# A change to a kernel

A Trainium2 kernel in raw Bass for eight cores. Each change is traced through the code before it is run; then its result is given, and at the end why.

## The inputs

From the reference program:

~~~python
kernel_name = 'mk_vit_tower_cls_d1_tok_img768_r4_4e0fca'
~~~

The reference program's inputs, by name, type and shape, before any split over the cores:

~~~text
x: float32 [64, 224, 224, 3]
cls_tok: float32 [1, 1, 192]
L0_tok_W: float32 [192, 768]
L0_tok_b: float32 [192]
L0_tok_cls_token: float32 [1, 1, 192]
L0_tok_pos_embed: float32 [1, 197, 192]
L0_attn_W_attn: float32 [192, 576]
L0_attn_b_attn: float32 [576]
L0_attn_W_proj: float32 [192, 192]
L0_attn_b_proj: float32 [192]
L0_ffn_phi: float32 [64, 16, 192]
L0_ffn_ln_g: float32 [64, 192]
L0_ffn_ln_b: float32 [64, 192]
L0_ffn_w1: float32 [64, 192, 384]
L0_ffn_b1: float32 [64, 384]
L0_ffn_w2: float32 [64, 384, 192]
L0_ffn_b2: float32 [64, 192]
~~~

## The kernel

This version passes the check below. Parts that the changes do not touch are left out, as marked.

~~~python
from contextlib import ExitStack
import concourse.bass as bass
from concourse import mybir
F32 = mybir.dt.float32
F32R = mybir.dt.float32r
ALU = mybir.AluOpType
ACT = mybir.ActivationFunctionType
AX = mybir.AxisListType
def vit_tower(
    nc: bass.Bass,
    xT_in: bass.AP,
    cls_tok: bass.AP,
# ... lines 13 to 30 left out
):
    B, _, KC, NPATCH = xT_in.shape
    EMB = WT_in.shape[2]
    TOK = NPATCH + 2
    TT = TOK // 2
# ... lines 36 to 38 left out
    HG = 4
    GROUPS = HEADS // HG
    FC = 96
    NX = 2 * w1_in.shape[0]
    SJ = phiT_in.shape[2]
    SLOTS = 128 * SJ
# ... lines 45 to 55 left out
    YW = EMB + 1
# ... lines 57 to 60 left out
    with ctx:
        def sb(name, shape, dtype=F32):
            return ctx.enter_context(nc.sbuf_tensor(name, shape, dtype))
        def sbp(phase, name, shape, dtype=F32):
            return phase.enter_context(nc.sbuf_tensor(name, shape, dtype))
        def sem(name):
            return ctx.enter_context(nc.semaphore(name))
        def wait_past(eng, signal, value):
            if value > 0:
                eng.wait_ge(signal, value)
        ctx.enter_context(nc.allow_non_contiguous_dma(reason="rows of a token's features or of a patch"))
        ct_d = nc.dram_tensor("combine_scratch", (B, 128, SJ * TOK), F32, kind="Internal").ap()
        ps = ctx.enter_context(nc.psum_tensor("ps", [128, 8, 512], F32))
        ident = sb("ident", [128, 128])
        minus_half = sb("minus_half", [128, 32])
        eps_ln = sb("eps_ln", [128, 8])
        spare = sb("spare", [128, 1])
        gT = sb("gT", [128, 3, PAIRS])
        bT = sb("bT", [128, 3, PAIRS])
        b1T = sb("b1T", [128, HC, NX])
        ew1 = [sb("ew1_0", [128, 3, HID])]
        early = [sb(f"early{u}", [128, max(KC * TOK, 3 * HID, 2 * HC * EMB)]) for u in range(3)]
        h2_all = sb("h2_all", [TT, B, 2, EMB])
# ... lines 84 to 92 stand in the diff
        tok_diag = sb("tok_diag", [TT, 2, TT])
        phase_a = ExitStack()
# ... lines 95 to 100 left out
        phiT = sbp(phase_a, "phiT", [FC, 2, SJ, 128])
# ... lines 102 to 117 left out
        xn1T = sbp(phase_a, "xn1T", [FC + 1, 2, TOK])
        qk_twice = sbp(phase_a, "qk_twice", [128, 2, GROUPS, TOK])
        q_high = sbp(phase_a, "q_high", [128, GROUPS, TOK], F32R)
        qT = sbp(phase_a, "qT", [128, GROUPS, TOK], F32R)
        k_high = sbp(phase_a, "k_high", [128, GROUPS, HG, TOK], F32R)
        k_rest = sbp(phase_a, "k_rest", [128, GROUPS, HG, TOK], F32R)
# ... lines 124 to 126 left out
        PT = sbp(phase_a, "PT", [TT, 3, HEADS, TT])
        den = sbp(phase_a, "den", [128, GROUPS, TOK])
        onT = sbp(phase_a, "onT", [128, GROUPS, TOK])
        st2 = sbp(phase_a, "st2", [TT, 2, 6])
        mv2 = sbp(phase_a, "mv2", [TT, 2, 2])
# ... lines 132 to 137 stand in the diff
        slot_max = sbp(phase_a, "slot_max", [128, SJ])
        E = sbp(phase_a, "E", [TT, 2, SLOTS])
        rz = sbp(phase_a, "rz", [128, SJ])
# ... lines 141 to 174 left out
        def load_x(eng, i):
            eng.dma_start(xT[i % 2][:, :, 2:TOK], xT_in[i]).then_inc(x_loaded[i % 2], 16)
# ... lines 177 to 199 left out
        def setup_pool(pool):
            pool.memset(ident[:, :], 0.0).then_inc(pool_set, 1)
# ... lines 202 to 220 left out
        def setup_dve(dve):
# ... lines 222 to 231 left out
            dve.tensor_reduce(parity[:, :], ident[:, :].rearrange("p (s u r) -> p s u r", s=4, u=2)[:, :, 1, :],
                              AX.XY, ALU.add).then_inc(parity_ready, 1)
# ... lines 234 to 237 left out
        def setup_norms_dve(dve):
# ... lines 239 to 243 left out
            for c in range(2):
                dve.tensor_reduce(phisum[:, c, :], phisq[:, c, :, :].rearrange("f j (p n) -> f p j n", p=NPX),
                                  AX.XY, ALU.add).then_inc(phisum_ready, 1)
# ... lines 247 to 293 left out
        LT_copied = sem("LT_copied")
        smax_ready = sem("smax_ready")
        tpart_ready = sem("tpart_ready")
# ... lines 297 to 300 left out
        tbc_copied = sem("tbc_copied")
        U_ready = sem("U_ready")
        CT_ready = sem("CT_ready")
        Td_first_ready = sem("Td_first_ready")
        Td_ready = sem("Td_ready")
        TdT_ready = sem("TdT_ready")
        E_ready = sem("E_ready")
        CT_stored = sem("CT_stored")
        Xs_ready = sem("Xs_ready")
# ... lines 310 to 320 stand in the diff
        class pe_att:
            @staticmethod
            def embed(pe, i, t):
# ... lines 324 to 329 left out
                for k in range(KC):
                    mm = pe.matmul(ps[0:TT, 3, t * EMB:(t + 1) * EMB], xT[i % 2][:, k, t * TT:(t + 1) * TT],
                                   WT[:, k, :], start=(k == 0), stop=(k == KC - 1))
                if t == 1:
                    mm.then_inc(Z_ready, 1)
            @staticmethod
            def turn(pe, i, src, bank, ready, done):
# ... lines 337 to 339 left out
                for t in range(2):
                    for c in range(2):
                        mm = pe.transpose(ps[0:FC, bank, c * TOK + t * TT:c * TOK + (t + 1) * TT],
                                          src[:, t, c * FC:(c + 1) * FC], ident[0:TT, 0:TT])
                mm.then_inc(done, 1)
            @staticmethod
            def qk(pe, i, j):
# ... lines 347 to 351 left out
                for c in range(2):
                    n = FC + 1 - c
                    mm = pe.matmul(ps[:, j, 0:TOK], wqk[0:n, c, j, :], xn1T[0:n, c, :], start=(c == 0), stop=(c == 1))
                mm.then_inc(qk_ready, 1)
            @staticmethod
            def v(pe, i):
                if i == 0:
                    pe.wait_ge(wv_loaded, 32)
                for t in range(2):
                    for c in range(2):
                        n = FC + 1 - c
                        mm = pe.matmul(ps[0:TT, 4, t * EMB:(t + 1) * EMB], xn1T[0:n, c, t * TT:(t + 1) * TT],
                                       wv[0:n, c, :], start=(c == 0), stop=(c == 1))
                mm.then_inc(v_ready, 1)
            @staticmethod
            def scores(pe, i, j):
# ... lines 368 to 376 left out
                for k, keys in enumerate((k_high, k_rest)):
                    for g in range(0, HG, 2):
                        mm = pe.matmul(ps[0:TT, 1 + g // 2, :].rearrange("p (g t) -> p g t", g=2)[:, :, 0:TOK],
                                       qT[:, j, TT:TOK], keys[:, j, g:g + 2, :], start=(k == 0), stop=(k == 1))
                mm.then_inc(S_ready, 1)
            @staticmethod
            def probs_turn(pe, i, j):
# ... lines 384 to 388 left out
                for c in range(3):
                    for g in range(HG):
                        mm = pe.transpose(ps[0:TT, c, g * TT:(g + 1) * TT],
                                          S[:, HG * j + g, c * TT:(c + 1) * TT], ident[0:TT, 0:TT])
                mm.then_inc(PT_ready, 1)
            @staticmethod
            def weigh(pe, i, part, embedded):
                pe.wait_ge(PT_copied, i * GROUPS + 2 + part)
                pe.wait_ge(v_copied, i + 1)
# ... lines 398 to 407 stand in the diff
                    for g in range(HG):
                        mm = pe.matmul(o[32 * g:32 * (g + 1), 1, :], vaug[:, 1, HG * j + g, :], PT[:, 2, HG * j + g, :],
                                       start=False, stop=True)
                mm.then_inc(O_ready, 1)
            @staticmethod
            def proj(pe, i):
# ... lines 414 to 416 left out
                for t in range(2):
                    for j in range(GROUPS):
                        mm = pe.matmul(ps[0:TT, 3, t * EMB:(t + 1) * EMB], onT[:, j, t * TT:(t + 1) * TT],
                                       wproj[:, j, :], start=(j == 0), stop=(j == GROUPS - 1))
                mm.then_inc(proj_ready, 1)
        class act_att:
            @staticmethod
            def turn(act, i, dst, bank, ready, done):
                act.wait_ge(ready, i + 1)
                act.activation(dst[0:FC, :, :], ps[0:FC, bank, 0:2 * TOK].rearrange("p (c t) -> p c t", c=2),
                               ACT.Copy).then_inc(done, 1)
            @staticmethod
            def qk(act, i):
# ... lines 430 to 436 left out
                for g in range(HG):
                    act.activation(head_keys(k_high, g), qk_twice[32 * g:32 * (g + 1), 1, :, :],
                                   ACT.Copy).then_inc(k_high_ready, 1)
            @staticmethod
            def v(act, i):
# ... lines 442 to 445 left out
                act.activation(vaug[:, :, :, 0:HS],
                               ps[0:TT, 4, 0:2 * EMB].rearrange("p (t n r) -> p t n r", t=2, r=HS),
                               ACT.Copy).then_inc(v_copied, 1)
# ... lines 449 to 457 left out
            def probs_turn(act, i, j):
# ... lines 459 to 461 left out
                act.activation(PT[:, :, HG * j:HG * (j + 1), :].rearrange("p c g t -> p c (g t)"),
                               ps[0:TT, 0:3, 0:HG * TT],
                               ACT.Copy).then_inc(PT_copied, 1)
# ... lines 465 to 474 left out
        class dve_att:
# ... lines 476 to 493 left out
            def spread(dve, i, part):
                first, second = ([u * HS + r % HS for r in range(2 * HS)] for u in range(2))
                if part == 0:
                    dve.wait_ge(qk_ready, i * GROUPS + 2)
                    for j, rows_ in ((0, first), (1, second)):
                        dve.stream_shuffle(qk_twice[:, :, j, :], ps[:, 0:2, 0:TOK], rows_)
                else:
                    dve.wait_ge(qk_ready, i * GROUPS + 3)
                    for qk, rows_ in ((0, first), (1, second)):
                        m = dve.stream_shuffle(qk_twice[:, qk, 2, :], ps[:, 2, 0:TOK], rows_)
                    m.then_inc(qk_spread, 1)
# ... lines 505 to 519 left out
            def softmax(dve, i, j):
# ... lines 521 to 526 left out
                dve.scalar_tensor_tensor(out=s[:, :, 0:TT],
                                         in0=ps[0:TT, 0, 0:HG * TE].rearrange("p (g t) -> p g t", g=HG)[:, :, 0:TT],
                                         scalar=-SCALE, in1=mask[:, 0:TT].unsqueeze(1).broadcast_to([TT, HG, TT]),
                                         op0=ALU.mult, op1=ALU.add).then_inc(S_masked, 1)
                dve.scalar_tensor_tensor(out=s[:, :, TT:],
                                         in0=ps[0:TT, 1:3, :].rearrange("p b (g t) -> p (b g) t", g=2)[:, :, 0:TOK],
                                         scalar=-SCALE, in1=mask[:, TT:].unsqueeze(1).broadcast_to([TT, HG, TOK]),
                                         op0=ALU.mult, op1=ALU.add).then_inc(S_masked, 1)
                dve.wait_ge(S_masked, 2 * n)
                for t in range(2):
                    m = dve.tensor_reduce(mn[:, t, HG * j:HG * (j + 1)], s[:, :, t * TT:(2 * t + 1) * TT], AX.X,
                                          ALU.min)
                m.then_inc(mn_ready, 1)
            @staticmethod
# ... lines 541 to 547 stand in the diff
                dve.reciprocal(den[:, js, :], den[:, js, :]).then_inc(rden_ready, 1)
                dve.wait_ge(rden_ready, n)
                wait_past(dve, proj_ready, i)
                dve.tensor_tensor(onT[:, js, :], o, den[:, js, :], ALU.mult).then_inc(onT_ready, 1)
            @staticmethod
            def resid(dve, i):
                dve.wait_ge(proj_ready, i + 1)
                dve.wait_ge(hb_ready, i + 1)
                dve.tensor_tensor(h2_all[:, i, :, :], ps[0:TT, 3, 0:2 * EMB].rearrange("p (t e) -> p t e", t=2),
# ... lines 557 to 559 left out
            def norm2(dve, i):
                dve.wait_ge(rs2_ready, i + 1)
                wait_past(dve, Xs_ready, (i - 1) * 4)
# ... lines 563 to 567 left out
        def pool_k(pool, i):
            wait_past(pool, S_ready, i * GROUPS)
            pool.wait_ge(qk_spread, i + 1)
            for g in range(POOL_HEADS):
                pool.wait_ge(k_high_ready, i * HG + g + 1)
                pool.tensor_tensor(head_keys(k_rest, g), qk_twice[32 * g:32 * (g + 1), 1, :, :],
                                   head_keys(k_high, g), ALU.subtract).then_inc(k_split_pool, 1)
# ... lines 575 to 581 left out
        def logits_bank(i, k):
            return k if i == B - 1 else (6, 7, 5, 4)[k]
        def tokmax_bank(i):
            return 7 if i == B - 1 else 4 if i == B - 2 else 5
        class pe_moe:
            @staticmethod
            def logits(pe, i, k):
                if k == 0:
# ... lines 590 to 592 left out
                    if i < B - 1:
                        wait_past(pe, xs_ready, i * 4)
                if k == 3:
                    pe.wait_ge(v_copied, min(i + 2, B))
                for j in (2 * k, 2 * k + 1):
                    for c in range(2):
                        mm = pe.matmul(ps[:, logits_bank(i, k), (j % 2) * TOK:(j % 2 + 1) * TOK], phiT[:, c, j, :],
                                       xn2T[:, c, :], start=(c == 0), stop=(c == 1))
                mm.then_inc(LT_ready, 1)
            @staticmethod
            def tokmax_turn(pe, i):
                pe.wait_ge(tpart_ready, i + 1)
                for t in range(2):
                    mm = pe.transpose(ps[0:TT, tokmax_bank(i), t * 128:(t + 1) * 128], tok_part[:, t * TT:(t + 1) * TT],
                                      ident[:, :])
                mm.then_inc(tpartT_ready, 1)
            @staticmethod
            def tokmax_spread(pe, i):
                pe.wait_ge(tdiag_ready, i + 1)
                for t in range(2):
                    mm = pe.matmul(ps[:, tokmax_bank(i), 256 + t * TT:256 + (t + 1) * TT], ones[:, :], tok_diag[:, t, :],
                                   start=True, stop=True)
                mm.then_inc(tbc_ready, 1)
            @staticmethod
            def shifted_turn(pe, i, embedded):
                pe.wait_ge(Td_first_ready, i + 1)
                pe.wait_ge(Td_ready, 2 * (i + 1))
                pe.wait_ge(LT_copied, (i + 1) * 4)
                pe.wait_ge(xn1T_copied, embedded)
# ... lines 622 to 634 stand in the diff
                        mm = pe.matmul(ps[:, 6 + k % 2, (j % 2) * (EMB + 1):(j % 2 + 1) * (EMB + 1)],
                                       E[:, t, j * 128:(j + 1) * 128], xn2(i)[:, t, :],
                                       start=(t == 0), stop=(t == 1))
                mm.then_inc(Xs_ready, 1)
        class act_moe:
            @staticmethod
# ... lines 641 to 649 stand in the diff
                wait_past(act, U_ready, i)
                act.activation(tok_bc[:, :], ps[:, tokmax_bank(i), 256:256 + TOK], ACT.Copy).then_inc(tbc_copied, 1)
# ... lines 652 to 658 stand in the diff
                for t in range(2):
# ... lines 660 to 665 stand in the diff
                o = seg(6 + k % 2, EMB + 1)
                for u in range(2):
                    j = 2 * k + u
                    wait_past(act, ein_loaded[j], i * 16)
                    x_ = act.activation(xs[:, j, :], o[:, u, 0:EMB], ACT.Copy, scale=rz[:, j:j + 1])
                x_.then_inc(xs_ready, 1)
        SLOT_PARTS = (slice(0, SJ // 2), slice(SJ // 2, 3 * SJ // 4), slice(3 * SJ // 4, SJ))
        class dve_moe:
            @staticmethod
# ... lines 675 to 694 stand in the diff
                dve.wait_ge(tpartT_ready, i + 1)
                dve.tensor_reduce(tok_max[:, :], ps[0:TT, tokmax_bank(i), 0:256].rearrange("p (t n) -> p t n", t=2), AX.X,
                                  ALU.max).then_inc(tmax_ready, 1)
                dve.wait_ge(tmax_ready, i + 1)
                for t in range(2):
                    d = dve.tensor_scalar(tok_diag[:, t, :], ident[0:TT, 0:TT], tok_max[:, t:t + 1], None,
                                          ALU.mult)
                d.then_inc(tdiag_ready, 1)
            @staticmethod
            def dispatch(dve, i, k):
                n = i * 4 + k + 1
                dve.wait_ge(Xs_ready, n)
                dve.reciprocal(rz[:, 2 * k:2 * k + 2], seg(6 + k % 2, EMB + 1)[:, :, EMB]).then_inc(rz_ready, 1)
        PE_ORDER = ["a.s0", "n.spread", "n.x3", "e.embed0", "a.s1", "e.embed1", "m.turn2", "a.s2", "m.l0", "a.p0",
                    "m.l1", "a.p1", "m.l2", "m.l3", "a.p2", "e.turn1", "a.w0", "m.dturn", "e.q0", "e.q1", "e.q2",
                    "a.w1", "m.x0", "m.x1", "a.proj", "m.tokmax", "e.v", "m.x2"]
        ACT_ORDER = ["n.spread", "a.s0", "n.x3", "m.turn2", "m.before", "a.s1", "m.l0", "a.p0", "a.s2", "m.l1",
                     "a.p1", "m.l2", "m.l3", "e.turn1", "a.p2", "m.dturn", "e.qk", "m.x0", "m.x1", "e.v", "m.x2"]
        DVE_ORDER = ["a.s0", "n.x3", "m.norm2", "a.s1", "a.s2", "e.embed", "e.norm1", "m.slot0", "m.slot1",
# ... lines 714 to 729 stand in the diff
                    run_pe(pe, i + 1, "m", ["m" + s[1:]])
                if s[0] == "n" and i >= 2:
                    run_pe(pe, i - 1, "m", ["m" + s[1:]])
                if s[0] not in parts:
# ... lines 734 to 747 stand in the diff
                    keep_busy(pe, 7, 6)
                if s == "a.p2" and i == 0:
                    keep_busy(pe, 7, 8)
                if s in ("e.embed0", "e.embed1"):
                    pe_att.embed(pe, i + 1, int(s[7]))
                elif s == "e.turn1":
                    wait_past(pe, LT_copied, 4 * (i - 1) + 3)
                    pe_att.turn(pe, i + 1, xn1, 5, xn1_ready, xn1T_ready)
                elif s in ("e.q0", "e.q1", "e.q2"):
                    pe_att.qk(pe, i + 1, int(s[3]))
                elif s == "e.v":
                    pe_att.v(pe, i + 1)
                elif s in ("a.s0", "a.s1", "a.s2"):
# ... lines 761 to 763 left out
                elif s in ("a.w0", "a.w1"):
                    pe_att.weigh(pe, i, int(s[3]), min(i + 2, B))
                elif s == "a.proj":
                    pe_att.proj(pe, i)
                elif s == "m.turn2":
                    if i < B:
                        wait_past(pe, tbc_copied, i - 1)
                    pe_att.turn(pe, i - 1, xn2(i - 1), 5, xn2_ready, xn2T_ready)
                elif s[:3] == "m.l":
                    pe_moe.logits(pe, i - 1, int(s[3]))
                elif s == "m.tokmax":
                    pe_moe.tokmax_turn(pe, i - 1)
                elif s == "m.spread":
# ... lines 777 to 782 stand in the diff
            for s in order:
                if s[0] == "z":
# ... lines 785 to 787 left out
                if s[0] not in parts:
# ... lines 789 to 792 left out
                elif s == "e.qk":
                    act_att.qk(act, i + 1)
                elif s == "e.v":
# ... lines 796 to 798 left out
                elif s in ("a.p0", "a.p1", "a.p2"):
                    act_att.probs_turn(act, i, int(s[3]))
                elif s == "m.turn2":
                    wait_past(act, LT_ready, (i - 1) * 4)
                    act_att.turn(act, i - 1, xn2T, 5, xn2T_ready, xn2T_copied)
                elif s[:3] == "m.l":
                    act_moe.logits(act, i - 1, int(s[3]))
                elif s == "m.spread":
                    act_moe.spread(act, i - 1)
                elif s[:3] == "m.x":
                    act_moe.rows(act, i - 1, int(s[3]))
                elif s == "m.before":
                    if i >= 2:
# ... lines 812 to 817 stand in the diff
                    run_dve(dve, i + 1, "m", ["m" + s[1:]])
                if s[0] == "n" and i >= 2:
                    run_dve(dve, i - 1, "m", ["m" + s[1:]])
                if s[0] not in parts:
# ... lines 822 to 828 left out
                elif s == "e.norm1":
                    dve_att.norm1(dve, i + 1)
                elif s in ("e.spread0", "e.spread1"):
                    dve_att.spread(dve, i + 1, int(s[8]))
                elif s == "e.k":
                    dve_att.k(dve, i + 1)
                elif s in ("a.s0", "a.s1", "a.s2"):
                    dve_att.softmax(dve, i, int(s[3]))
                elif s in ("a.weigh0", "a.weigh1"):
                    dve_att.weigh(dve, i, int(s[7]))
                elif s == "a.proj":
                    dve_att.resid(dve, i)
                elif s == "m.norm2":
                    dve_att.norm2(dve, i - 1)
                elif s in ("m.slot0", "m.slot1", "m.slot2"):
                    dve_moe.slotmax(dve, i - 1, int(s[6]))
                elif s == "m.tokpart":
# ... lines 846 to 851 stand in the diff
                    dve_moe.dispatch(dve, i - 1, int(s[3]))
# ... lines 853 to 868 stand in the diff
            if "e" in parts:
                pool_rstd(pool, i + 1, mv1, ve1, rs1, mv1_ready, ve1_ready, rs1_ready, xn1_ready)
            if "m" in parts:
                pool_shift(pool, i - 1)
            if "e" in parts:
                if i == -1:
                    pool.wait_ge(keys_cleared, 2)
                pool_k(pool, i + 1)
            if "a" in parts:
                pool_rstd(pool, i, mv2, ve2, rs2, mv2_ready, ve2_ready, rs2_ready, xn2_ready)
            if "e" in parts:
                wait_past(pool, h2_ready, i + 1)
# ... lines 881 to 887 stand in the diff
            for j in (2 * k, 2 * k + 1):
                sp.dma_start(ein[j][i:128:B, 0:GE * EMB], xs[:, j, :]
# ... lines 890 to 896 stand in the diff
                setup_phi(eng)
            run(eng, 0, "ae")
# ... lines 899 to 905 left out
        BATCHES = [range(0, 2), range(2, GE)] + [range(j * GE, (j + 1) * GE) for j in range(1, SJ)]
        ew1 += [sb(f"ew1_{u}", [128, 3, HID]) for u in range(2, NW1)]
        ew2 += [sb(f"ew2_{u}", [128, 2, HC, EMB]) for u in range(2, NW2)]
        gelu_first = sb("gelu_first", [128, 1])
        est = sb("est", [128, NX, 6])
        emv = sb("emv", [128, NX, 2])
        eve = sb("eve", [128, NX])
        ers = sb("ers", [128, NX])
# ... lines 914 to 920 stand in the diff
        est_ready = sem("est_ready")
        emv_ready = sem("emv_ready")
# ... lines 923 to 930 left out
        Y_copied = sem("Y_copied")
# ... lines 932 to 948 left out
        def store_outputs(sp, p):
            sp.wait_ge(Y_copied, p + 1)
# ... lines 951 to 955 left out
        class pe_expert:
            @staticmethod
            def turn(pe, p):
# ... lines 959 to 961 left out
                for c in range(3):
                    mm = pe.transpose(ps[:, turn_bank(p), c * 128:(c + 1) * 128],
                                      ein[2 * p // GE][:, e * EMB + c * 128:e * EMB + (c + 1) * 128], ident[:, :])
                mm.then_inc(eh_turned, 1)
            @staticmethod
            def hidden(pe, p):
# ... lines 968 to 971 left out
                for u in range(2):
                    if (p, u) == (0, 1):
                        pe_expert.turn(pe, 1)
                    for m in range(HC):
                        pe.matmul(ps[:, hidden_bank(p, u), m * 128:(m + 1) * 128], w[:, 2 * u, m * 128:(m + 1) * 128],
                                  x[:, 2 * u, :], start=(m == 0), stop=False)
                for m in range(HC):
                    for u in range(2):
                        half = slice(u * REST, (u + 1) * REST)
                        mm = pe.matmul(ps[:, hidden_bank(p, u), m * 128:(m + 1) * 128],
                                       w[half, 1, m * 128:(m + 1) * 128], x[half, 1, :],
                                       start=False, stop=(m == HC - 1))
# ... lines 984 to 990 stand in the diff
                wait_past(pe, Y_copied, p - 1)
                for u in range(2):
                    for c in range(HC):
                        mm = pe.matmul(ps[:, out_bank(p), u * EMB:(u + 1) * EMB], hid[p % 2][:, u, c, :],
                                       ew2[p % NW2][:, u, c, :], start=(c == 0), stop=(c == HC - 1))
                mm.then_inc(Y_ready, 1)
        class act_expert:
            @staticmethod
            def hidden(act, p):
                act.wait_ge(H_ready, p + 1)
                wait_past(act, Y_ready, p - 1)
                for u in range(2):
                    for m in range(HC):
                        g = act.activation(hid[p % 2][:, u, m, :], ps[:, hidden_bank(p, u), m * 128:(m + 1) * 128],
                                           ACT.Gelu, bias=b1T[:, m, 2 * p + u:2 * p + u + 1])
                g.then_inc(hid_ready, 1)
        class dve_expert:
# ... lines 1008 to 1025 left out
            def turned(dve, p):
                if p == 0:
                    dve.wait_ge(cols_loaded, 3 * 16)
                dve.wait_ge(eh_turned, p + 1)
                wait_past(dve, H_ready, p - NT + 1)
                for c in range(3):
                    e = dve.tensor_scalar(ehT[p % NT][:, c, :], ps[:, turn_bank(p), c * 128:(c + 1) * 128],
                                          gT[:, c, p:p + 1], bT[:, c, p:p + 1], ALU.mult, ALU.add)
                e.then_inc(ehT_ready, 1)
            @staticmethod
            def outputs(dve, p):
                dve.wait_ge(Y_ready, p + 1)
                wait_past(dve, ys_moved[p % NY], p // NY * 32)
                dve.tensor_copy(ys[p % NY][:, :, :].rearrange("q u e -> q (u e)"),
                                ps[:, out_bank(p), 0:2 * EMB]).then_inc(Y_copied, 1)
# ... lines 1041 to 1044 left out
            def bias(dve, j):
# ... lines 1046 to 1049 left out
                dve.tensor_tensor(cys[j][:, :, 0:EMB], cys[j][:, :, 0:EMB],
                                  b2q[:, j, :].unsqueeze(1).broadcast_to([128, B, EMB]), ALU.add).then_inc(biased, 1)
# ... lines 1052 to 1057 left out
        def combine_pe(pe, i, js):
            for t in range(2):
                for j in js:
                    if t == 0:
                        pe.wait_ge(biased, j + 1)
                    mm = pe.matmul(ps[0:TT, combine_bank(i) + t, 0:YW], CT_all[i][:, j, t * TT:(t + 1) * TT],
                                   cys[j][:, i, :], start=(j == 0), stop=(j == SJ - 1))
            if js.stop == SJ:
                mm.then_inc(comb_ready, 1)
# ... lines 1067 to 1077 left out
        with nc.Block() as blk:
            @blk.sync
            def _(sp):
                setup_sp(sp)
                load_w1(sp, 0)
                for i in range(B):
# ... lines 1084 to 1086 left out
                    if i == B - 1:
                        sp.wait_ge(Z_ready, B)
                        load_w2(sp, 0)
                        load_w1(sp, 1)
# ... lines 1091 to 1100 stand in the diff
                for p in range(2, NW1):
                    load_w1(sp, p)
# ... lines 1103 to 1105 left out
                for p in range(PAIRS):
# ... lines 1107 to 1109 left out
                    if p >= 1:
                        if p - 1 + NW2 < PAIRS:
                            sp.wait_ge(Y_ready, p)
# ... lines 1113 to 1121 stand in the diff
                for i in range(B):
                    sp.wait_ge(out_ready, i + 1)
# ... lines 1124 to 1126 left out
            @blk.tensor
            def _(pe):
# ... lines 1129 to 1148 stand in the diff
                    if combine_bank(i) == 4:
                        pe.wait_ge(hid_ready, PAIRS)
                    if combine_bank(i) == 6:
                        pe.wait_ge(Y_copied, PAIRS)
                    combine_pe(pe, i, range(SJ - 1))
# ... lines 1154 to 1163 stand in the diff
            def _(act):
                setup_act(act)
                all_turns(act, run_act, [ACT_LAST])
                act.wait_ge(ident_set, 1)
                act.wait_ge(cols_loaded, 3 * 16)
# ... lines 1169 to 1177 stand in the diff
                all_turns(dve, run_dve, [DVE_LAST])
                for n in BATCHES[0]:
                    dve_expert.stats(dve, n)
                dve_expert.moments(dve, 0)
                for n in BATCHES[1][0:2]:
# ... lines 1183 to 1192 stand in the diff
                for n in range(4, 6):
                    dve_expert.norm(dve, n)
                dve_expert.ones_column(dve, 0)
# ... lines 1196 to 1203 stand in the diff
                        for n in range(2 * p + 6, 2 * p + 8):
# ... lines 1205 to 1212 stand in the diff
                    if ahead and ahead.stop % GE == 0:
                        dve_expert.moments(dve, ahead.stop // GE)
                    if p % (GE // 2) == GE // 2 - 1 and p >= GE - 1:
                        dve_expert.bias(dve, p // (GE // 2) - 1)
                dve_expert.outputs(dve, PAIRS - 1)
                dve_expert.bias(dve, SJ - 1)
                for i in range(B):
                    combine_dve(dve, i)
            @blk.gpsimd
# ... lines 1222 to 1232 stand in the diff
PATCH = 16
HALF = 96
ROWS = 128
def lay_out(inputs):
# ... lines 1237 to 1254 left out
    shared = {
# ... lines 1256 to 1271 left out
        'w1': np.asarray(inputs['L0_ffn_w1']).reshape(-1, 3, ROWS, hid).transpose(0, 2, 1, 3),
# ... lines 1273 to 1279 left out
def kernel(**inputs):
    import numpy as np
    import concourse.bacc as bacc
    from concourse.bass_utils import run_bass_kernel_spmd
    xs, shared = lay_out(inputs)
# ... lines 1285 to 1291 stand in the diff
    args.append(nc.dram_tensor("out", (images, tokens, emb), F32, kind="ExternalOutput").ap())
    vit_tower(nc, *args)
# ... lines 1294 to 1296 left out
~~~

## The check

Each version is built for the chip and then run in the instruction-level simulator with its race detector on. The run must end, and the outputs must be finite and agree with the reference within bounds. A version can fail by a data race, a semaphore race, a deadlock, NaN or inf, wrong values, a read of memory that it has not written, or a refusal by the build. The simulator fills memory that was never written with NaN and refuses most reads of bytes that still belong to an earlier tile.

## Change 1, to the kernel above

~~~diff
--- before.py
+++ after.py
@@ -84,9 +84,8 @@
         ein = [sb(f"ein{j}", [128, GE * YW]) for j in range(SJ)]
         ones = sb("ones", [TT, 128])
         xs = sb("xs", [128, SJ, EMB])
-        LT = sb("LT", [128, SJ, TOK])
-        Td = sb("Td", [128, SJ, TOK])
-        CT = Td
+        LT_all = [sb(f"LT{u}", [128, SJ, TOK]) for u in range(2)]
+        Td_all = [sb(f"Td{u}", [128, SJ, TOK]) for u in range(2)]
         tok_part = sb("tok_part", [128, TOK])
         tok_max = sb("tok_max", [TT, 2])
         tok_bc = sb("tok_bc", [128, TOK])
@@ -132,6 +131,10 @@
         ve2 = sbp(phase_a, "ve2", [TT, 2])
         rs2 = sbp(phase_a, "rs2", [TT, 2])
         xn2_all = sbp(phase_a, "xn2", [TT, 4, EMB + 1])
+        def LT(i):
+            return LT_all[i % 2]
+        def Td(i):
+            return Td_all[i % 2]
         def xn2(i):
             return xn2_all[:, 2 * (i % 2):2 * (i % 2) + 2, :]
         xn2T = sbp(phase_a, "xn2T", [FC, 2, TOK])
@@ -310,11 +313,19 @@
         rz_ready = sem("rz_ready")
         xs_ready = sem("xs_ready")
         ein_loaded = [sem(f"ein_loaded{j}") for j in range(SJ)]
+        smax_last_ready = sem("smax_last_ready")
+        Td_last_ready = sem("Td_last_ready")
+        TdT_last_ready = sem("TdT_last_ready")
+        E_last_ready = sem("E_last_ready")
+        LAST = B - 1
+        LAST_TURN_BANK = (5, 0, 1, 2)
         def seg(bank, width=TOK):
             return ps[:, bank, 0:2 * width].rearrange("p (c t) -> p c t", c=2)
         def head_keys(dst, g):
             return dst[32 * g:32 * (g + 1), :, g, :]
         SUM_ROWS = [HS + r % HS for r in range(2 * HS)]
+        def weigh_bank(i, j):
+            return 3 if j < 2 else 0 if i == LAST else 4
         def keep_busy(pe, bank, times):
             for _ in range(times):
                 pe.matmul(ps[:, bank, 0:128], ident[:, :], ident[:, :], start=True, stop=True)
@@ -398,10 +409,10 @@
                 if part == 0:
                     pe.wait_ge(h_ready, embedded)
                     wait_past(pe, h2_ready, i)
-                else:
+                elif i < LAST:
                     wait_past(pe, E_ready, 2 * i - 1)
                 for j in ((0, 1), (2,))[part]:
-                    o = ps[:, (3, 3, 4)[j], (j % 2) * TOK:(j % 2 + 1) * TOK].rearrange("p (c t) -> p c t", c=2)
+                    o = ps[:, weigh_bank(i, j), (j % 2) * TOK:(j % 2 + 1) * TOK].rearrange("p (c t) -> p c t", c=2)
                     for g in range(HG):
                         pe.matmul(o[32 * g:32 * (g + 1)], vaug[:, 0, HG * j + g, :], PT[:, 0:2, HG * j + g, :],
                                   start=True, stop=False)
@@ -541,7 +552,7 @@
             def weigh(dve, i, part):
                 js = (slice(0, 2), slice(2, 3))[part]
                 n = 2 * i + part + 1
-                o = ps[:, (3, 4)[part], 0:(js.stop - js.start) * TOK].rearrange("p (j t) -> p j t", t=TOK)
+                o = ps[:, weigh_bank(i, 2 * part), 0:(js.stop - js.start) * TOK].rearrange("p (j t) -> p j t", t=TOK)
                 dve.wait_ge(O_ready, n)
                 dve.stream_shuffle(den[:, js, :], o, SUM_ROWS).then_inc(den_moved, 1)
                 dve.wait_ge(den_moved, n)
@@ -622,13 +633,23 @@
                 for t in range(2):
                     for j in range(SJ):
                         mm = pe.transpose(ps[0:TT, 4 + 2 * t + j // 4, (j % 4) * 128:(j % 4 + 1) * 128],
-                                          Td[:, j, t * TT:(t + 1) * TT], ident[:, :])
+                                          Td(i)[:, j, t * TT:(t + 1) * TT], ident[:, :])
                     mm.then_inc(TdT_ready, 1)
             @staticmethod
+            def last_turn(pe, k):
+                pe.wait_ge(Td_last_ready, k + 1)
+                for t in range(2):
+                    for u in range(2):
+                        mm = pe.transpose(ps[0:TT, LAST_TURN_BANK[k], (2 * t + u) * 128:(2 * t + u + 1) * 128],
+                                          Td(LAST)[:, 2 * k + u, t * TT:(t + 1) * TT], ident[:, :])
+                mm.then_inc(TdT_last_ready, 1)
+            @staticmethod
             def dispatch(pe, i, k):
-                if k == 0:
+                if i == LAST:
+                    pe.wait_ge(E_last_ready, k + 1)
+                elif k == 0:
                     pe.wait_ge(E_ready, 2 * (i + 1))
-                if k >= 2:
+                if k >= 2 or i == LAST:
                     pe.wait_ge(xs_ready, i * 4 + k - 1)
                 for j in (2 * k, 2 * k + 1):
                     for t in range(2):
@@ -641,9 +662,9 @@
             def logits(act, i, k):
                 act.wait_ge(LT_ready, i * 4 + k + 1)
                 if k == 0:
-                    wait_past(act, U_ready, i)
-                    wait_past(act, tpart_ready, i)
-                act.activation(LT[:, 2 * k:2 * k + 2, :], seg(logits_bank(i, k)), ACT.Copy).then_inc(LT_copied, 1)
+                    wait_past(act, U_ready, i - 1)
+                    wait_past(act, tpart_ready, i - 1)
+                act.activation(LT(i)[:, 2 * k:2 * k + 2, :], seg(logits_bank(i, k)), ACT.Copy).then_inc(LT_copied, 1)
             @staticmethod
             def spread(act, i):
                 act.wait_ge(tbc_ready, i + 1)
@@ -652,7 +673,7 @@
             @staticmethod
             def combine(act, i):
                 act.wait_ge(U_ready, i + 1)
-                act.activation(CT[:, :, :], CT[:, :, :], ACT.Exp).then_inc(CT_ready, 1)
+                act.activation(Td(i)[:, :, :], Td(i)[:, :, :], ACT.Exp).then_inc(CT_ready, 1)
             @staticmethod
             def dispatch(act, i):
                 wait_past(act, Xs_ready, i * 4)
@@ -660,6 +681,13 @@
                     act.wait_ge(TdT_ready, 2 * i + t + 1)
                     act.activation(E[:, t, :], ps[0:TT, 4 + 2 * t:6 + 2 * t, :].rearrange("p k n -> p (k n)"),
                                    ACT.Exp).then_inc(E_ready, 1)
+            @staticmethod
+            def last_dispatch(act, k):
+                act.wait_ge(TdT_last_ready, k + 1)
+                act.wait_ge(Xs_ready, LAST * 4)
+                act.activation(E[:, :, 2 * k * 128:2 * (k + 1) * 128],
+                               ps[0:TT, LAST_TURN_BANK[k], :].rearrange("p (t n) -> p t n", t=2),
+                               ACT.Exp).then_inc(E_last_ready, 1)
             @staticmethod
             def rows(act, i, k):
                 act.wait_ge(rz_ready, i * 4 + k + 1)
@@ -675,20 +703,31 @@
             def slotmax(dve, i, part):
                 js = SLOT_PARTS[part]
                 dve.wait_ge(LT_copied, i * 4 + 2 + part)
-                dve.tensor_reduce(slot_max[:, js], LT[:, js, :], AX.X, ALU.max).then_inc(smax_ready, 1)
+                dve.tensor_reduce(slot_max[:, js], LT(i)[:, js, :], AX.X, ALU.max).then_inc(smax_ready, 1)
             @staticmethod
             def shift(dve, i, part):
                 js = SLOT_PARTS[part]
                 dve.wait_ge(smax_ready, 3 * i + part + 1)
-                wait_past(dve, TdT_ready, 2 * i)
-                wait_past(dve, CT_stored, i * 16)
-                dve.tensor_tensor(Td[:, js, :], LT[:, js, :],
+                wait_past(dve, TdT_ready, 2 * (i - 1))
+                wait_past(dve, CT_stored, (i - 1) * 16)
+                dve.tensor_tensor(Td(i)[:, js, :], LT(i)[:, js, :],
                                   slot_max[:, js].unsqueeze(2).broadcast_to([128, js.stop - js.start, TOK]),
                                   ALU.subtract).then_inc(Td_ready, 1)
             @staticmethod
+            def last_shift(dve, k):
+                js = slice(2 * k, 2 * k + 2)
+                dve.wait_ge(LT_copied, LAST * 4 + k + 1)
+                dve.tensor_reduce(slot_max[:, js], LT(LAST)[:, js, :], AX.X, ALU.max).then_inc(smax_last_ready, 1)
+                dve.wait_ge(smax_last_ready, k + 1)
+                if k == 0:
+                    dve.wait_ge(CT_stored, (LAST - 1) * 16)
+                dve.tensor_tensor(Td(LAST)[:, js, :], LT(LAST)[:, js, :],
+                                  slot_max[:, js].unsqueeze(2).broadcast_to([128, 2, TOK]),
+                                  ALU.subtract).then_inc(Td_last_ready, 1)
+            @staticmethod
             def tokpart(dve, i):
                 wait_past(dve, tpartT_ready, i)
-                dve.tensor_reduce(tok_part[:, :], LT[:, :, :].rearrange("p j t -> p t j"), AX.X,
+                dve.tensor_reduce(tok_part[:, :], LT(i)[:, :, :].rearrange("p j t -> p t j"), AX.X,
                                   ALU.max).then_inc(tpart_ready, 1)
             @staticmethod
             def tokmax(dve, i):
@@ -714,16 +753,15 @@
                      "m.shift1", "m.slot2", "m.shift2", "a.weigh0", "e.spread0", "e.spread1", "a.weigh1", "m.x0",
                      "m.x1", "m.tokpart", "e.k", "m.tokmax", "a.proj", "m.x2"]
         PE_LAST = ["a.s0", "n.spread", "n.x3", "a.s1", "m.turn2", "a.s2", "m.l0", "a.p0", "m.l1", "a.p1", "m.l2",
-                   "m.l3", "a.p2", "a.w0", "m.dturn", "a.w1", "m.x0", "m.x1", "a.proj", "m.tokmax", "m.spread",
-                   "m.x2", "z.turn2", "m.x3", "z.l0", "z.l1", "z.l2", "z.l3", "z.dturn", "z.x0", "z.x1", "z.x2",
-                   "z.x3"]
+                   "m.l3", "a.p2", "a.w0", "a.w1", "m.dturn", "m.x0", "m.x1", "a.proj", "m.x2", "m.x3", "z.turn2",
+                   "z.l0", "z.l1", "m.tokmax", "z.d0", "z.l2", "z.x0", "z.d1", "m.spread", "z.l3", "z.x1", "z.d2",
+                   "z.d3", "z.x2"]
         ACT_LAST = ["n.spread", "a.s0", "n.x3", "m.turn2", "m.before", "a.s1", "m.l0", "a.p0", "a.s2", "m.l1", "a.p1",
-                    "m.l2", "m.l3", "a.p2", "m.dturn", "m.x0", "m.x1", "m.spread", "m.x2", "z.turn2", "z.before",
-                    "m.x3", "z.l0", "z.l1", "z.l2", "z.l3", "z.dturn", "z.x0", "z.x1", "z.x2", "z.x3"]
+                    "m.l2", "m.l3", "a.p2", "m.dturn", "m.x0", "m.x1", "m.x2", "z.turn2", "m.x3", "z.l0", "z.l1",
+                    "z.d0", "z.l2", "z.x0", "z.d1", "m.spread", "z.l3", "z.x1", "z.d2", "z.d3", "z.x2", "z.x3"]
         DVE_LAST = ["a.s0", "n.x3", "m.norm2", "a.s1", "a.s2", "m.slot0", "m.slot1", "m.shift1", "m.slot2",
-                    "m.shift2", "a.weigh0", "a.weigh1", "m.x0", "m.x1", "m.tokpart", "a.proj", "m.tokmax", "z.norm2",
-                    "m.x2", "m.x3", "z.slot0", "z.slot1", "z.slot2", "z.shift1", "z.shift2", "z.x0", "z.x1", "z.x2",
-                    "z.x3"]
+                    "m.shift2", "a.weigh0", "a.weigh1", "m.x0", "m.x1", "a.proj", "m.x2", "z.norm2", "m.x3",
+                    "m.tokpart", "z.c0", "z.c1", "m.tokmax", "z.c2", "z.x0", "z.c3", "z.x1"]
         def run_pe(pe, i, parts, order=PE_ORDER):
             for s in order:
                 if s[0] == "z":
@@ -734,14 +772,6 @@
                     continue
                 if s == "e.turn1" and i == -1:
                     keep_busy(pe, 7, 12)
-                if s == "m.spread" and i == B - 1:
-                    keep_busy(pe, 5, 9)
-                if s == "m.dturn" and i == B:
-                    pe.wait_ge(tbc_copied, B - 1)
-                    pe.wait_ge(xs_ready, (B - 1) * 4)
-                    keep_busy(pe, 4, 8)
-                if s == "m.x0" and i == B:
-                    keep_busy(pe, 0, 4)
                 if s == "a.s0" and i == 0:
                     keep_busy(pe, 7, 14)
                 if s == "a.p1" and i == 0:
@@ -777,6 +807,8 @@
                     pe_moe.tokmax_spread(pe, i - 1)
                 elif s == "m.dturn":
                     pe_moe.shifted_turn(pe, i - 1, min(i + 2, B))
+                elif s in ("m.d0", "m.d1", "m.d2", "m.d3"):
+                    pe_moe.last_turn(pe, int(s[3]))
                 elif s[:3] == "m.x":
                     pe_moe.dispatch(pe, i - 1, int(s[3]))
         def run_act(act, i, parts, order=ACT_ORDER):
@@ -812,6 +844,8 @@
                         act_moe.combine(act, i - 2)
                 elif s == "m.dturn":
                     act_moe.dispatch(act, i - 1)
+                elif s in ("m.d0", "m.d1", "m.d2", "m.d3"):
+                    act_moe.last_dispatch(act, int(s[3]))
         def run_dve(dve, i, parts, order=DVE_ORDER):
             for s in order:
                 if s[0] == "z":
@@ -846,6 +880,8 @@
                     dve_moe.tokpart(dve, i - 1)
                 elif s == "m.tokmax":
                     dve_moe.tokmax(dve, i - 1)
+                elif s in ("m.c0", "m.c1", "m.c2", "m.c3"):
+                    dve_moe.last_shift(dve, int(s[3]))
                 elif s in ("m.shift1", "m.shift2"):
                     dve_moe.shift(dve, i - 1, int(s[7]))
                 elif s[:3] == "m.x":
@@ -853,16 +889,19 @@
         def pool_combine(pool, i):
             pool.wait_ge(tbc_copied, i + 1)
             pool.wait_ge(LT_copied, (i + 1) * 4)
-            pool.wait_ge(TdT_ready, 2 * (i + 1))
-            pool.tensor_tensor(CT[:, :, :], LT[:, :, :],
+            if i == LAST:
+                pool.wait_ge(TdT_last_ready, 4)
+            else:
+                pool.wait_ge(TdT_ready, 2 * (i + 1))
+            pool.tensor_tensor(Td(i)[:, :, :], LT(i)[:, :, :],
                                tok_bc[:, :].unsqueeze(1).broadcast_to([128, SJ, TOK]),
                                ALU.subtract).then_inc(U_ready, 1)
         def pool_shift(pool, i):
             js = SLOT_PARTS[0]
             pool.wait_ge(smax_ready, 3 * i + 1)
-            wait_past(pool, TdT_ready, 2 * i)
-            wait_past(pool, CT_stored, i * 16)
-            pool.tensor_tensor(Td[:, js, :], LT[:, js, :],
+            wait_past(pool, TdT_ready, 2 * (i - 1))
+            wait_past(pool, CT_stored, (i - 1) * 16)
+            pool.tensor_tensor(Td(i)[:, js, :], LT(i)[:, js, :],
                                slot_max[:, js].unsqueeze(2).broadcast_to([128, js.stop - js.start, TOK]),
                                ALU.subtract).then_inc(Td_first_ready, 1)
         def run_pool(pool, i, parts):
@@ -881,7 +920,7 @@
                 pool.tensor_tensor(hb[:, :, :], h[:, :, :],
                                    bproj[:, :].unsqueeze(1).broadcast_to([TT, 2, EMB]),
                                    ALU.add).then_inc(hb_ready, 1)
-            if "m" in parts and i < B:
+            if "m" in parts and i < LAST:
                 pool_combine(pool, i - 1)
         def move_xs(sp, i, k):
             sp.wait_ge(xs_ready, i * 4 + k + 1)
@@ -890,7 +929,7 @@
                              ).then_inc(ein_loaded[j], 16)
         def store_combine(sp, i):
             sp.wait_ge(CT_ready, i + 1)
-            sp.dma_start(ct_d[i], CT[:, :, :].rearrange("p j t -> p (j t)")).then_inc(CT_stored, 16)
+            sp.dma_start(ct_d[i], Td(i)[:, :, :].rearrange("p j t -> p (j t)")).then_inc(CT_stored, 16)
         def all_turns(eng, run, last=(), setup_phi=None):
             run(eng, -1, "e")
             if setup_phi is not None:
@@ -914,7 +953,8 @@
         ehT = [sb(f"ehT{u}", [128, 3, 128]) for u in range(NT)]
         hid = [sb(f"hid{u}", [128, 2, HC, 128]) for u in range(2)]
         ys = [sb(f"ys{u}", [128, 2, EMB]) for u in range(NY)]
-        CT_all = [sb(f"CT_all{i}", [128, SJ, TOK]) for i in range(B - 1)] + [CT]
+        STORED = B - 2
+        CT_all = [sb(f"CT_all{i}", [128, SJ, TOK]) for i in range(STORED)] + [Td(i) for i in range(STORED, B)]
         cys = [sb("cys0", [128, B, YW])] + [e[:, :].rearrange("q (i f) -> q i f", i=B) for e in ein[0:SJ - 1]]
         b2q = sb("b2q", [128, SJ, EMB])
         crd = sb("crd", [TT, B, 2])
@@ -984,7 +1024,9 @@
                 mm.then_inc(H_ready, 1)
             @staticmethod
             def outputs(pe, p):
-                if p == 1:
+                if p == 0:
+                    pe.wait_ge(xs_ready, 4 * B)
+                if p == 3:
                     pe.wait_ge(tbc_copied, B)
                 pe.wait_ge(w2_loaded[p % NW2], (p // NW2 + 1) * 16)
                 pe.wait_ge(hid_ready, p + 1)
@@ -1091,10 +1133,8 @@
                         load_w2(sp, 1)
                     if i >= 1:
                         for k in range(4):
-                            if (i, k) == (B - 1, 3):
-                                store_combine(sp, i - 1)
                             move_xs(sp, i - 1, k)
-                        if i < B - 1:
+                        if i - 1 < STORED:
                             store_combine(sp, i - 1)
                 for k in range(4):
                     move_xs(sp, B - 1, k)
@@ -1113,9 +1153,9 @@
                             load_w2(sp, p - 1 + NW2)
                         store_outputs(sp, p - 1)
                     i = p - (PAIRS - B)
-                    if 0 <= i < B - 1:
+                    if 0 <= i < STORED:
                         if i == 0:
-                            sp.wait_ge(CT_stored, (B - 1) * 16)
+                            sp.wait_ge(CT_stored, STORED * 16)
                         sp.dma_start(CT_all[i][:, :, :].rearrange("p j t -> p (j t)"), ct_d[i]
                                      ).then_inc(ct_loaded[i], 16)
                 store_outputs(sp, PAIRS - 1)
@@ -1129,20 +1169,22 @@
                 pe.wait_ge(ident_set, 1)
                 keep_busy(pe, 7, 12)
                 all_turns(pe, run_pe, [PE_LAST])
-                keep_busy(pe, 5, 8)
+                pe.wait_ge(E_last_ready, 2)
                 pe_expert.turn(pe, 0)
-                keep_busy(pe, 5, 6)
+                pe_moe.dispatch(pe, LAST, 3)
+                pe.wait_ge(E_last_ready, 4)
+                pe.wait_ge(tbc_copied, LAST)
                 for p in range(PAIRS):
                     pe_expert.hidden(pe, p)
                     if p + 2 < PAIRS:
                         pe_expert.turn(pe, p + 2)
-                    if p == 1:
-                        pe.wait_ge(xs_ready, 4 * B)
-                        pe_moe.tokmax_turn(pe, B - 1)
-                    if p == 2:
-                        pe_moe.tokmax_spread(pe, B - 1)
+                    if p == 3:
+                        pe.wait_ge(Y_copied, 2)
+                        pe_moe.tokmax_turn(pe, LAST)
                     if p >= 1:
                         pe_expert.outputs(pe, p - 1)
+                    if p == 3:
+                        pe_moe.tokmax_spread(pe, LAST)
                 pe_expert.outputs(pe, PAIRS - 1)
                 for i in range(B // 2):
                     pe.wait_ge(ct_loaded[i], 16)
@@ -1154,10 +1196,10 @@
                 for i in range(B // 2):
                     combine_pe(pe, i, range(SJ - 1, SJ))
                 for i in range(B // 2, B):
-                    if i < B - 1:
+                    if i < STORED:
                         pe.wait_ge(ct_loaded[i], 16)
                     else:
-                        pe.wait_ge(CT_ready, B)
+                        pe.wait_ge(CT_ready, i + 1)
                     pe.wait_ge(out_ready, i - B // 2 + 1)
                     combine_pe(pe, i, range(SJ))
             @blk.scalar
@@ -1169,9 +1211,10 @@
                 act.activation(gelu_first[:, :], ident[:, 0:1], ACT.Gelu)
                 for p in range(PAIRS):
                     act_expert.hidden(act, p)
-                    if p == 1:
-                        act_moe.spread(act, B - 1)
-                act_moe.combine(act, B - 1)
+                    if p == 3:
+                        act_moe.spread(act, LAST)
+                for i in range(STORED, B):
+                    act_moe.combine(act, i)
             @blk.vector
             def _(dve):
                 setup_dve(dve)
@@ -1183,10 +1226,12 @@
                     dve_expert.stats(dve, n)
                 for n in BATCHES[0]:
                     dve_expert.norm(dve, n)
+                dve_moe.dispatch(dve, LAST, 2)
+                dve_expert.turned(dve, 0)
+                dve_moe.dispatch(dve, LAST, 3)
                 for n in BATCHES[1][2:]:
                     dve_expert.stats(dve, n)
                 dve_expert.moments(dve, 1)
-                dve_expert.turned(dve, 0)
                 for n in range(2, 4):
                     dve_expert.norm(dve, n)
                 dve_expert.turned(dve, 1)
@@ -1196,8 +1241,8 @@
                 for p in range(PAIRS):
                     if p + 2 < PAIRS:
                         dve_expert.turned(dve, p + 2)
-                        if p == 1:
-                            dve_moe.tokmax(dve, B - 1)
+                        if p == 3:
+                            dve_moe.tokmax(dve, LAST)
                         if (p + 3) % (GE // 2) == 0 and p + 3 < PAIRS:
                             dve_expert.ones_column(dve, (p + 3) // (GE // 2))
                     if p + 3 < PAIRS:
@@ -1205,8 +1250,8 @@
                             dve_expert.norm(dve, n)
                     if p >= 1:
                         dve_expert.outputs(dve, p - 1)
-                    if p == 0:
-                        dve_moe.tokpart(dve, B - 1)
+                    if p == 1:
+                        dve_moe.tokpart(dve, LAST)
                     ahead = range(2 * p + STAT_LEAD if p >= 1 else GE, min(2 * p + STAT_LEAD + 2, NX))
                     for n in ahead:
                         dve_expert.stats(dve, n)
@@ -1222,11 +1267,11 @@
             def _(pool):
                 setup_pool(pool)
                 all_turns(pool, run_pool, setup_phi=setup_phi_pool)
-                run_pool(pool, B, "m")
                 pool_rstd_rows(pool, 0)
                 pool_rstd_rows(pool, 1)
+                pool_combine(pool, LAST - 1)
                 pool_rstd_rows(pool, 2)
-                pool_combine(pool, B - 1)
+                pool_combine(pool, LAST)
                 for g in range(3, len(BATCHES)):
                     pool_rstd_rows(pool, g)
 CORES = 8
@@ -1285,7 +1330,7 @@
     images = xs[0].shape[0]
     tokens = xs[0].shape[3] + 2
     emb = shared['WT'].shape[2]
-    nc = bacc.Bacc("TRN2", target_bir_lowering=False)
+    nc = bacc.Bacc("TRN2", target_bir_lowering=False, dynamic_dma_scratch_size=1024)
     args = [nc.dram_tensor("in_xT", xs[0].shape, F32, kind="ExternalInput").ap()]
     for name, a in shared.items():
         args.append(nc.dram_tensor(f"in_{name}", a.shape, F32, kind="ExternalInput").ap())
~~~

### Trace

**Step 1. Hunks in order.**
- `LT`, `Td`, `CT` become `LT_all[2]`, `Td_all[2]`, selected by `i % 2`.
- New semaphores `smax_last_ready`, `Td_last_ready`, `TdT_last_ready`, `E_last_ready`; `LAST_TURN_BANK = (5, 0, 1, 2)`; `weigh_bank` moves j=2 of the last image to bank 0.
- PE `last_turn` is added; `dispatch` gets a last-image branch.
- ACT `logits` waits for `i - 1`; `last_dispatch` is added.
- DVE and Pool shifts wait for `TdT_ready 2*(i-1)` and `CT_stored (i-1)*16`; `last_shift` is added.
- PE, ACT and DVE `_LAST` orders are rewritten; busy matmuls and their waits are removed.
- `STORED = B - 2`: the last two images stay in `Td`.
- Expert phase: `tokpart` at p=1, `tokmax` and `spread` at p=3. Pool combines of the last two images come after the batches' rstd work.
- DMA scratch becomes 1024.

**Step 2. Sizes.** `ein[j][i:128:B, 0:GE*EMB]` takes 128 rows of EMB, so 128/B·GE = 128 and GE = B. `BATCHES[1][2:]` is used as a real piece, and `range(B // 2)` meets combine banks 4 and 6. B = 8 fits both, with SJ = 8 and LAST = 7. B's definition is only by shape, so this is inferred. The space growth is 2·8·TOK·4 bytes, less one `CT_all` buffer later. The scratch shrinks, but the total cannot be formed from the printed lines.

**Step 3. Do the bank moves in the last turn collide?** `a.w1` writes bank 0 after `PT_copied, i*GROUPS+3`, so ACT has finished reading banks 0 to 2. `m.dturn` writes banks 4 to 7 after `LT_copied, (i+1)*4`. `z.turn2` uses bank 5, whose exp reader is covered by the `E_ready` wait in `m.x0`. `z.d0` reuses bank 5 behind `Td_last_ready 1`, which rests on `LT_copied`, after logits that need the xn2T copy (part of that wait is left out). `z.d1`, `z.d2`, `z.d3` use banks 0, 1, 2. `Td_last_ready` of 2, 3, 4 implies the copies of l0 through l1, l2 and l3, so those banks are free. `z.x0` waits `xs_ready 27`, freeing bank 6; `z.x1` waits 28, freeing bank 7. Nothing collides in the printed lines.

**Step 4. Can the last turn deadlock?** DVE runs c0, c1, m.tokmax, c2, x0, c3, x1. ACT runs l0, l1, d0, l2, x0, d1, m.spread, l3, x1, d2, d3, x2, x3. PE runs l0, l1, m.tokmax, d0, l2, x0, d1, m.spread, l3, x1, d2, d3, x2. c2 needs l2, which ACT issues before waiting for rz of x0. c3 needs l3, which needs m.spread, whose `tdiag` comes from m.tokmax, earlier on DVE. The remaining two DVE dispatches stand after the first norms, and those need only `pool_rstd_rows(0)`. `pool_rstd_rows(1)` needs `moments(1)`, after `dispatch(LAST, 3)`, whose PE half waits `E_last_ready 4`, supplied by d3. No cycle.

**Step 5. Expert phase.** Pool's group 3 rstd is behind `pool_combine(LAST)`, which needs `tbc_copied 8`, from ACT at p=3. DVE norms of group 3 start at expert 16, so 2p+6 = 16 and p = 5, after `tokmax` at p=3. PE at p=3 waits `Y_copied 2`, which DVE reaches at p=2. `outputs(3)` waits `tbc_copied, B`, so bank 7 is guarded if it is the output bank; `out_bank` is left out. ACT `hidden(3)` needs `Y_ready 2`, already given. This order progresses.

**Step 6. Are the doubled buffers protected?** `LT(i)` overwrites `LT(i-2)` after `U_ready ≥ i-1` and `tpart_ready ≥ i-1`: images 0 to i-2 have been consumed. The shift reads precede that combine through `TdT_ready`. Each of those semaphores has one in-order producer, so the lower threshold names the right event.

**Step 7. Does the same lowering hold for the store?** `CT_stored` is incremented by DMAs: `sp.dma_start(ct_d[i], Td(i)...).then_inc(CT_stored, 16)`. Shift i now waits `(i - 1) * 16` before overwriting `Td(i-2)`. Formerly it waited `i * 16`, every store issued so far, so only one could be outstanding.
- i=1: no wait; this uses the second buffer.
- i=2: waits 16, meant as store 0. Can store 1 be in flight? Store 1 needs `CT_ready 2`, from ACT `m.before` in turn 3. Shift 2 in turn 3 needs `LT_copied` of image 2, which ACT produces after that `m.before`. Hence store 1 can already be issued when DVE's wait is evaluated.
- Does anything make store 0 complete before store 1 is issued? SP goes through `move_xs` and `store_combine` with no printed wait on `CT_stored`. Combine 1 follows shift 1, which waited for 0 stores. So nothing printed does; lines 1084 to 1086 are left out.
- i=4: waits 48. Combine 3 follows shift 3, which waited 32, meant as stores 0 and 1. Nothing printed makes store 2 complete before store 3 is issued, so by the printed lines 16 further increments may come from either.
- LAST: waits 96 = 6·16, all six stores, which is exact.

**Step 8. Does queue order save it?** Both stores are SP DMAs. The Trainium skill's DMA page says completion is not FIFO per issuing engine, and that two DMAs sharing one semaphore let a wait be met by the later one's early increments. It advises one semaphore per in-flight slot. Other recurring transfers here follow that: `x_loaded[i % 2]`, `ct_loaded[i]`, `ys_moved[p % NY]`. `CT_stored` for two buffers does not. Pool's `pool_shift` has the same threshold and the same defect. The consequence is that `Td(i-2)` may be overwritten while its store still reads it.

**Step 9. Late combines.** `combine(6)` and `combine(7)` run in place on their own parities, and PE waits `CT_ready, i + 1` for both. `last_shift` orders reduce before subtract through `smax_last_ready`. New operands keep one PSUM input or SBUF inputs from partition 0, so they are legal.

**Step 10. Weighing.** The rescheduled tail closes on banks and progress. The open fault is `CT_stored`: an intermediate threshold can be met by increments of two unordered DMAs. The forecast is a semaphore race. What weighs against it is that the stores lie nearly a whole image apart and the detector may treat one queue's stores as ordered.

Verdict before the run: it fails with a semaphore race (chance of passing: 36 in 100).

### Result

The version failed with a semaphore race.

~~~text
SemaphoreRace: Pool (I-5949) waits for semaphore $187 CT_stored >= 80, which can be met by SP (I-146) (incremented it to 80) and also by SP (I-160) (incremented it to 96): on hardware the wait may pass after either.
~~~

## Trying a fix

Step 7 found this fault: Pool's `pool_shift` of image 6 waits for 80, stores 0 to 4, while SP's store 5 (to 96) is unordered. DVE's `shift` shares it. One wait in `store_combine` for the earlier stores orders every increment and mends both.

~~~diff
--- before.py
+++ after.py
@@ -930,4 +930,5 @@
         def store_combine(sp, i):
             sp.wait_ge(CT_ready, i + 1)
+            wait_past(sp, CT_stored, i * 16)
             sp.dma_start(ct_d[i], Td(i)[:, :, :].rearrange("p j t -> p (j t)")).then_inc(CT_stored, 16)
         def all_turns(eng, run, last=(), setup_phi=None):
~~~

Store i is now issued only after i * 16 has arrived, so an uncounted increment always follows the counted ones. Both shifts and the exact waits for 96 then name one event. The new wait is on stores already issued, so it closes no cycle, and it needs no new semaphore or space. The remaining risk is a second fault in the rescheduled tail, where several bank and wait lines are left out. Chance of passing: 83 in 100.

The patched version passed the check.

The pass confirms that ordering the stores ends the race; the patched version was not run on a chip. It cures the fault with more order than needed: stores of different buffers may no longer overlap, and SP's later transfers queue behind the new wait. The change's two buffers remain, and `shift` of image i can still overlap store i - 1. Both places with the lowered wait are covered by the one line.

## Why change 1 failed

For a wait for at least a count, an increment that it did not count is safe when ordered after the wait or after the increments counted. By the Trainium skill's DMA page, completion is not FIFO per issuing engine. Before the change the wait was `i * 16`, every store issued so far. At `(i - 1) * 16` it leaves store i - 1 uncounted, and at the reported wait, for 80, that store (to 96) is ordered neither after the wait nor after the store that incremented to 80. On a chip Pool could overwrite `Td` while its store still reads it, spoiling that image's combine data (not run).

The trace in hindsight. The forecast was right. Step 7 decided it and step 8 supplied the rule. The cases that step 7 works out are i = 2 and i = 4; the message shows a later one, on the Pool path that step 8 called "the same defect".

Step 1 is inexact in "come after the batches' rstd work": `pool_combine(pool, LAST - 1)` stands after groups 0 and 1 and `pool_combine(pool, LAST)` after group 2, while groups 3 and up follow both, as step 5 assumes.

Step 2 inferred B = 8; the increment to 96 is a sixth store, so B is at least 8. Steps 3, 5 and 7 leaned on left-out lines; the pass shows no second fault in the rescheduled tail. The failing result settles the doubt that the detector might order one queue's stores. Why 80 rather than the earlier 16 was reported is not shown.

To carry over. When a wait on a DMA semaphore is lowered, as here where one stored buffer became two, check whether a transfer that it no longer counts can be in flight, ordered neither after the wait nor after the transfers that it counts; if so, order it after either of them: for example, give each buffer its own semaphore and count, or issue each transfer only after the earlier ones have landed.
